# Graph network layer: neighbour sums, two-layer MLP, batch and layer normalisation

A Trainium2 kernel in raw Bass, and a series of changes to it. Each change is traced through the code, then its result is given.

Edges are cut into groups of 256, and twelve steps each take nine "C" windows and seven "G" windows. For a C window the tensor engine sums edge rows, split into three bf16 parts, into PSUM banks 4 to 7. It also counts source and target pairs in banks 0 to 2, from the scalar engine's `hit_l` and the vector engine's `hit_k`; the counts go to `cnt`, which later multiplies `xp`. For a G window the gpsimd engine gathers `x` rows onto the edge rows in `egat`, and the vector engine adds every window into `aggT`, which feeds the MLP and the normalisations. Counting semaphores order all engines, and a flag loaded from `wide` selects a general path.

## The inputs

The reference program's inputs, by name, type and shape:

~~~text
x: float32 [3125, 128]
src: int32 [53125]
dst: int32 [53125]
edge_attr_128: float32 [53125, 128]
L0_gnn_eps: float32 [1]
L0_gnn_W1: float32 [128, 256]
L0_gnn_b1: float32 [256]
L0_gnn_gamma: float32 [256]
L0_gnn_beta: float32 [256]
L0_gnn_W2: float32 [256, 128]
L0_gnn_b2: float32 [128]
~~~

## The kernel

This version passes the check below. Parts that the changes do not touch are left out, as marked.

~~~python
from contextlib import ExitStack
import concourse.bass as bass
from concourse import mybir
ALU = mybir.AluOpType
ACT = mybir.ActivationFunctionType
AX_X = mybir.AxisListType.X
F32 = mybir.dt.float32
F16 = mybir.dt.float16
BF16 = mybir.dt.bfloat16
I32 = mybir.dt.int32
P = 128
BANK = 512
LN_EPS = 1e-5
BN_EPS = 1e-5
ROWS = 2
GROUP = P * ROWS
WIN = 20
CHUNK = 3
STEPS_A = 12
ORDER = "CCGCGCCGCGCCGCGG"
LAG = 2
A_C = ORDER.count("C")
A_G = ORDER.count("G")
FILLS = ((3, 5), (5, 8), (8, 10), (10, 12))
B_C = 4
HALF = 4
RING = 4
RING_C = 3
SPARE = 72
PAD = 8192
PARTS = 3
def gnn_layer(nc, x, src, dst, edge, eps, w1, b1, gamma, beta, w2, b2, out):
    N, D = x.shape
    E = src.shape[0]
    H = w1.shape[1]
    HH = H // P
    NT = -(-N // P)
    NL = N - (NT - 1) * P
    NB = -(-N // BANK)
    Q = -(-E // (2 * GROUP))
    QW = 2 * GROUP
    QL = E - (Q - 1) * QW
    G = 2 * Q
    GL = E - (G - 1) * GROUP
    T = G * ROWS
    GC = STEPS_A * A_C
    GF = A_G
    CHUNKS = A_C // CHUNK
    STEP_W = A_C + A_G
    WA = GF
    WB = WA + STEPS_A * STEP_W
    GB = GC + GF + STEPS_A * A_G
    TILES = [-(-NT // (hi - lo)) for lo, hi in FILLS]
    NT_C = max(n * (hi - lo) for n, (lo, hi) in zip(TILES, FILLS))
    STARTS = [0] + [2 * ((lo * A_C * GROUP * N // E - SPARE // 2) // 2) for lo, hi in FILLS]
    CNT = 2 * -(-(-(-(GC - 1) * GROUP * N // E) + SPARE // 2 + WIN) // 2)
    SIZES = [hi - lo for lo, hi in zip(STARTS, STARTS[1:] + [CNT])]
    EARLY = list(range(STARTS[-1] // BANK))
    PLAIN = list(range(-(-CNT // BANK), NB - 1))
    BLOCKS = EARLY + PLAIN + list(range(len(EARLY), PLAIN[0])) + [NB - 1]
    LAST = 3
    KEYS = NT * WIN
    HJ = 2 * ROWS
    assert D == P and H == HH * P and GL > 0 and Q <= P and 4 * Q <= BANK and QW - QL <= GL
    assert A_G < G - GB < 2 * HALF + 2 and KEYS <= BANK and max(SIZES) <= BANK and NT == 4 * (NB - 1) + 1
    assert A_C == CHUNKS * CHUNK and A_C % RING_C == 0 and STEP_W % RING == 0 and HALF < A_G and RING_C < RING
    assert STEPS_A % 2 == 0 and ORDER[0] == "C" and CHUNKS > 1
    assert max(TILES) <= STEP_W and FILLS[-1][1] == STEPS_A and NT <= B_C * (G - GB - 1)
    place_c = [p for p in range(STEP_W) if ORDER[p] == "C"]
    place_g = [p for p in range(STEP_W) if ORDER[p] == "G"]
    def halves(n):
        return (0, HALF), (HALF, n)
    def width(b):
        return min(BANK, N - b * BANK)
    def rows_of(t):
        return NL if t == NT - 1 else P
    x_main = x[0:(NT - 1) * P, :].rearrange("(t p) d -> p t d", p=P)
    out_v = out[0:(NT - 1) * P, :].rearrange("(t p) d -> p t d", p=P)
    with ExitStack() as ctx:
        def sb(name, shape, dt=F32):
            return ctx.enter_context(nc.sbuf_tensor(name, shape, dt))
        def sem(name):
            return ctx.enter_context(nc.semaphore(name))
        big = sb("big", [P, NT_C * CNT // 2])
        at = [0]
        def part(n):
            v = big[:, at[0]:at[0] + n]
            at[0] += n
            assert at[0] <= NT_C * CNT // 2
            return v
        cnt = big[:, :].bitcast(F16).rearrange("p (t n) -> p t n", t=NT_C)
        cnt32 = big[:, :].rearrange("p (t n) -> p t n", t=NT_C)
        hT = part(HH * N).rearrange("p (h n) -> p h n", h=HH)
        oN = part(NT * D).rearrange("p (t d) -> p t d", d=D)
        hit_all = part(NB * BANK).rearrange("p (b n) -> p b n", b=NB)
        msg = part(ROWS * D).rearrange("p (j d) -> p j d", d=D)
        grow = part(ROWS * D).rearrange("p (j d) -> p j d", d=D)
        at[0] = 0
        srcf, dstf, dstm, keyf, lof = (part(QW)[0:Q, :] for _ in range(5))
        hiq, loq = (part(QW)[0:Q, :].bitcast(I32) for _ in range(2))
        xr = part(NT * D).rearrange("p (t d) -> p t d", d=D)
        T_SET = -(-at[0] // (CNT // 2))
        at[0] = 0
        xN = sb("xN", [P, NT, D])
        xp = sb("xp", [P, NT_C, PARTS, D], BF16)
        aggT = sb("aggT", [P, N + WIN])
        w1_sb = sb("w1_sb", [P, H])
        w2_sb = sb("w2_sb", [P, HH, D])
        col = sb("col", [P, 3, HH])
# ... lines 110 to 125 left out
        firsts_a = sb("firsts_a", [1, (STEPS_A + 1) * STEP_W], I32)
        gaps = sb("gaps", [P, 3, G])
        most = sb("most", [P, 4])
        TESTS = 8 + len(FILLS)
        bad = sb("bad", [P, TESTS + 1])
        tick = sb("tick", [P, 4])
        wide = sb("wide", [P, 1], I32)
        dcol = sb("dcol", [P, Q, HJ])
        rel = sb("rel", [P, T + 2 * HALF])
        key = sb("key", [P, T])
        nlo = sb("nlo", [P, Q, HJ])
        srci = sb("srci", [P, Q, HJ], I32)
        idx = sb("idx", [P, 2, A_G * ROWS], I32)
        ebuf = sb("ebuf", [P, CHUNKS, CHUNK, ROWS * D])
        erest = sb("erest", [P, CHUNKS, CHUNK, ROWS * D])
        elast = sb("elast", [P, CHUNKS, CHUNK, ROWS * D], BF16)
        egat = sb("egat", [P, A_G, ROWS * D])
        hit = sb("hit", [P, CHUNKS, CHUNK * ROWS, WIN], BF16)
        hit_f = sb("hit_f", [P, A_G, ROWS, WIN])
        hit_k = sb("hit_k", [P, RING_C, ROWS, KEYS], F16)
        far = sb("far", [P, RING_C, ROWS, P], F16)
        hit_l = sb("hit_l", [P, RING_C, ROWS, P], F16)
        bst = sb("bst", [P, HH, NB, 6])
        bag = sb("bag", [P, HH, 2])
        sd = sb("sd", [P, HH])
        rsd = sb("rsd", [P, HH])
        scl = sb("scl", [P, HH])
        ms = sb("ms", [P, HH])
        sft = sb("sft", [P, HH])
        epsc = sb("epsc", [P, 2])
        rl = sb("rl", [P, 2, BANK])
        lst = sb("lst", [P, NT, 6])
        lag = sb("lag", [P, NT, 2])
# ... lines 159 to 162 left out
        ps = ctx.enter_context(nc.psum_tensor("ps", [P, 8, BANK], F32))
        SUMS = RING
# ... lines 165 to 239 left out
        slot_loaded = [sem(f"slot_loaded{k}") for k in range(A_G)]
        def load_firsts(eng, name, i):
            regs = [eng.alloc_register(f"{name}{n}") for n in range(STEP_W)]
            eng.load(regs, firsts_a[0:1, bass.ds(i * STEP_W, STEP_W)])
            return [nc.snap(r, donate=True, min_val=0, max_val=CNT - WIN if ORDER[(n - LAG) % STEP_W] == "C" else N - 1)
                    for n, r in enumerate(regs)]
        def upper(v):
            return v.bitcast(BF16).rearrange("p (c two) -> p c two", two=2)[:, :, 1]
# ... lines 248 to 255 left out
        def _(sp):
# ... lines 257 to 262 left out
            def chunk(c, a):
                sp.dma_start(ebuf[:, a, :, :], edge_g[:, bass.ds(c * CHUNK, CHUNK), :]).then_inc(chunk_loaded[a], 16)
            def slot(g, k):
                sp.dma_start(egat[:, k, :], edge_g[:, bass.ds(g, 1), :].rearrange("p a c -> p (a c)")
                             ).then_inc(slot_loaded[k], 16)
            for k in range(GF):
                slot(GC + k, k)
# ... lines 270 to 273 left out
            with sp.If(flag != 0):
                def group(g):
                    sp.dma_start(ebuf[:, 0, 0, :], edge_g[:, g, :]).then_inc(gen_edges_loaded, 16)
                for a in range(CHUNKS):
                    sp.wait_ge(chunk_loaded[a], 16)
                for k in range(GF):
                    sp.wait_ge(slot_loaded[k], 16)
                group(0)
                with sp.Fori(1, G - 1) as g:
# ... lines 283 to 288 left out
            with sp.Else():
# ... lines 290 to 293 left out
                with sp.Fori(1, STEPS_A) as i:
                    for w in range(STEP_W):
# ... lines 296 to 299 left out
                        elif place_c.index(w) % CHUNK == CHUNK - 1:
                            a = place_c.index(w) // CHUNK
                            sp.wait_ge(window_summed, i * STEP_W + (WA - STEP_W + w + 1))
                            chunk(i * CHUNKS + a, a)
                sp.wait_ge(window_summed, WB - STEP_W + place_c[CHUNK - 1] + 1)
                chunk(STEPS_A * CHUNKS, 0)
                for n in range(G - 1 - GB):
                    k = n % A_G
                    sp.wait_ge(window_summed, WB - STEP_W + place_g[k] + 1 if n == k else WB + k + 1)
                    slot(GB + n, k)
                k = (G - 1 - GB) % A_G
                sp.wait_ge(window_summed, WB + k + 1)
                sp.dma_start(egat[tail_r:tail_r + 1, k, 0:D], tail_1).then_inc(tail_loaded, 16)
                sp.dma_start(egat[0:tail_r, k, :], tail_v).then_inc(tail_loaded, 16)
                sp.wait_ge(tail_loaded, 32)
                sp.sem_inc(slot_loaded[k], 16)
# ... lines 316 to 324 left out
        def _(pool):
            nc.gpsimd.memset(xN[:, NT - 1, :], 0.0).then_inc(x_padded, 1)
            nc.gpsimd.iota(diff[:, :], [[1, P]], base=0, channel_multiplier=-1,
                           allow_small_or_imprecise_dtypes=True).then_inc(constants_made, 1)
            nc.gpsimd.memset(ones[:, :], 1.0).then_inc(constants_made, 1)
            nc.gpsimd.iota(iota_w[:, :, :], [[0, HALF * ROWS], [1, WIN]], base=0, channel_multiplier=0,
                           allow_small_or_imprecise_dtypes=True).then_inc(constants_made, 1)
            nc.gpsimd.iota(iota_k[:, :], [[1, KEYS]], base=0, channel_multiplier=0,
                           allow_small_or_imprecise_dtypes=True).then_inc(constants_made, 1)
            nc.gpsimd.iota(iota_b[:, :], [[1, BANK]], base=0, channel_multiplier=0,
                           allow_small_or_imprecise_dtypes=True).then_inc(constants_made, 1)
            pool.wait_ge(path_known, 1)
            flag = pool.value_load(wide[0:1, 0:1], min_val=0, max_val=1)
            src_c = srci[:, :, :].rearrange("p q k -> p (q k)")
            def gather(to, ix, op=ALU.bypass):
                pool.sem_inc(gather_released, 1)
                return nc.gpsimd.indirect_dma_start(to, None, x[:, :], bass.IndirectOffsetOnAxis(ap=ix, axis=0),
                                                    compute_op=op)
            with pool.If(flag != 0):
                with pool.Fori(0, G) as g:
                    pool.wait_ge(gen_messages_made, g * 2)
                    nc.gpsimd.tensor_copy(idx[:, 0, 0:ROWS], src_c[:, bass.ds(g * ROWS, ROWS)]).then_inc(gen_indices_staged, 1)
                    pool.wait_ge(gen_indices_staged, g + 1)
                    for j in range(ROWS):
                        gather(grow[:, j, :], idx[:, 0, j:j + 1]).then_inc(gen_rows_gathered, 16)
                    pool.wait_ge(gen_rows_gathered, g * 32 + 32)
            with pool.Else():
                def fetch(s, a, n):
                    nc.gpsimd.tensor_copy(idx[:, a, 0:n * ROWS],
                                          src_c[:, bass.ds(s * (A_G * ROWS) + GC * ROWS, n * ROWS)]
                                          ).then_inc(indices_staged, 1)
                    pool.wait_ge(indices_staged, s + 1)
                    for k in range(n):
                        pool.wait_ge(slot_loaded[k], s * 16 + 16)
                        for j in range(ROWS):
                            m = k * ROWS + j
                            gather(egat[:, k, j * D:(j + 1) * D], idx[:, a, m:m + 1],
                                   ALU.add).then_inc(slot_gathered[k], 16)
                def fetched(s):
                    for k in range(A_G):
                        pool.wait_ge(slot_gathered[k], s * (16 * ROWS) + 16 * ROWS)
                for a in range(2):
                    fetch(a, a, A_G)
                with pool.Fori(1, (STEPS_A + 2) // 2) as i:
                    for a in range(2):
                        fetched(i * 2 + (a - 2))
                        fetch(i * 2 + a, a, A_G)
                fetched(STEPS_A)
                fetch(STEPS_A + 2, 0, G - GB - A_G)
            pool.wait_ge(x_turned, NB)
            pool.wait_ge(x_parts_made, 1)
            pool.wait_ge(x_rest_made, 1)
            pool.wait_ge(b2_ready, 2)
            nc.gpsimd.tensor_tensor(xN[:, :, :], xN[:, :, :], b2e[:, 0:D].unsqueeze(1).to_broadcast([P, NT, D]),
                                    ALU.add).then_inc(x_b2_added, 1)
        @block.scalar
        def _(act):
            act.dma_start(xN[:, 0:NT - 1, :], x_main).then_inc(x_loaded, 16)
            act.wait_ge(x_padded, 1)
            act.dma_start(xN[0:NL, NT - 1, :], x[(NT - 1) * P:N, :]).then_inc(x_loaded, 16)
            act.dma_start(row[0:1, 0:D], b2.unsqueeze(0)).then_inc(weights_loaded, 16)
# ... lines 386 to 388 left out
            for k, v in enumerate((b1, gamma, beta)):
                act.dma_start(col[:, k, :], v.rearrange("(h p) -> p h", p=P),
                              allow_slow_non_contiguous=True).then_inc(weights_loaded, 16)
            act.wait_ge(constants_made, 2)
            nc.scalar.activation(warm[0:1, 0:1], ones[0:1, 0:1], ACT.Sqrt).then_inc(table_warmed, 1)
            act.wait_ge(src_loaded, 32)
            act.wait_ge(src_padded, 1)
            nc.scalar.activation(srcf, srcq[:, :], ACT.Relu).then_inc(src_clipped, 1)
            nc.scalar.activation(dstm, srcq[:, :], ACT.Relu, scale=-1.0).then_inc(src_clipped, 1)
            act.wait_ge(x_loaded, 32)
            nc.scalar.activation(xp[:, 0:NT, 0, :], hi_x, ACT.Copy).then_inc(x_parts_made, 1)
            act.wait_ge(b2_ready, 2)
            for b in range(NB):
                act.wait_ge(x_turned, b + 1)
                nc.scalar.activation(aggT[:, b * BANK:b * BANK + width(b)], ps[:, b % 2, 0:width(b)], ACT.Copy,
                                     scale=b2e[:, D:D + 1]).then_inc(x_scaled, 1)
            act.wait_ge(x_rest_made, 1)
            nc.scalar.activation(xp[:, 0:NT, 1, :], hi_r, ACT.Copy).then_inc(x_parts_made, 1)
            act.wait_ge(path_known, 1)
            flag = act.value_load(wide[0:1, 0:1], min_val=0, max_val=1)
            with act.If(flag == 0):
                def distances(c, r):
                    for j in range(ROWS):
                        last = nc.scalar.activation(far[:, r, j, :], iota_k[:, 0:P], ACT.Abs,
                                                    bias=nlo_c[:, bass.ds(c * ROWS + j, 1)])
                    last.then_inc(distances_made, 1)
                def places(c, r):
                    act.wait_ge(distances_made, c + 1)
                    nc.scalar.activation(hit_l[:, r, :, :], far[:, r, :, :], ACT.Relu, bias=ones[:, 0:1],
                                         scale=-1.0).then_inc(place_hits_made, 1)
                def store(i, m, first):
                    act.wait_ge(counts_made, i * A_C + (m + 1 + RING_C))
                    act.wait_ge(counts_stored, i * A_C + (m + 1))
                    nc.scalar.activation(cnt[:, 0:NT, bass.ds(first + 1, WIN - 1)],
                                         ps[:, m % RING_C, 0:KEYS].rearrange("p (t n) -> p t n", n=WIN)[:, :, 1:WIN],
                                         ACT.Copy).then_inc(counts_stored, 1)
                nlo_c = nlo[:, :, :].rearrange("p q k -> p (q k)")
                act.wait_ge(constants_made, 4)
                act.wait_ge(slots_made, 5)
                for c in range(RING_C - 1):
                    distances(c, c)
                act.wait_ge(place_hits_made, 1)
                for c in range(RING_C - 1):
                    places(c, c)
                act.wait_ge(firsts_ordered, STEP_W)
                with act.Fori(0, STEPS_A) as i:
                    for m in range(A_C):
                        c = i * A_C + (m + RING_C - 1)
                        r = (m + RING_C - 1) % RING_C
                        act.wait_ge(place_hits_made, i * A_C + (m + 1))
                        distances(c, r)
                        if m == 0:
                            firsts = load_firsts(act, "first_act", i)
                        else:
                            store(i, m - 1, firsts[place_c[m - 1] + LAG])
                        act.wait_ge(counts_made, i * A_C + (m + RING_C))
                        places(c, r)
                    store(i, A_C - 1, firsts[place_c[A_C - 1] + LAG])
            act.wait_ge(x_parts_made, PARTS)
            for n in range(NB * HH):
                b, h = BLOCKS[n // HH], n % HH
                act.wait_ge(hidden_made, n + 1)
                nc.scalar.activation(hT[:, h, b * BANK:b * BANK + width(b)], ps[:, n % RING_C, 0:width(b)],
                                     ACT.Identity, bias=col[:, 0, h:h + 1]).then_inc(hidden_stored, 1)
            act.wait_ge(hidden_moments_made, HH)
            nc.scalar.activation(sd[:, :], bag[:, :, 1], ACT.Sqrt, bias=epsc[:, 0:1]).then_inc(deviation_made, 1)
            act.wait_ge(scale_steps, 4)
            for b in range(NB):
                hb = hT[:, 0, b * BANK:b * BANK + width(b)]
                nc.scalar.activation(hb, hb, ACT.Relu, scale=scl[:, 0:1], bias=sft[:, 0:1]).then_inc(relu_half0_made, 1)
            for b in range(NB + 1):
                if b < NB:
# ... lines 461 to 463 left out
                    nc.scalar.activation(lsd[0:r, t0:t1], lag[0:r, t0:t1, 1], ACT.Sqrt,
                                         bias=epsc[0:r, 1:2]).then_inc(row_deviations_made, 1)
                if b > 0:
                    t0, t1 = 4 * b - 4, min(4 * b, NT)
                    r = rows_of(t1 - 1)
                    act.wait_ge(row_shifts_made, b)
                    for t in range(t0, t1):
                        k = (t - t0) * D
                        nc.scalar.activation(oN[0:r, t, :], ps[0:r, (b + 3) % 8, k:k + D], ACT.Identity,
                                             scale=lrs[0:r, t:t + 1], bias=lnb[0:r, t:t + 1]).then_inc(rows_normalised, 1)
        @block.tensor
        def _(pe):
            pe.wait_ge(constants_made, 2)
            pe.wait_ge(ends_spread, 4)
            nc.tensor.matmul(ps[:, 2, 0:4 * Q], ones[0:Q, :], endd[:, :, :].rearrange("q k r -> q (k r)"),
                             start=True, stop=True).then_inc(ends_shared, 1)
            pe.wait_ge(ident_made, 1)
            for n, (a, need, count) in enumerate(((srcf, src_clipped, 1), (dstm, dst_rows_made, 2), (keyf, dst_rows_made, 3), (lof, src_rows_made, 3))):
                pe.wait_ge(need, count)
                v = a.rearrange("q (h p j) -> q h j p", h=2, j=ROWS)
                for k in range(HJ):
                    last = nc.tensor.transpose(ps[:, 3 + n, k * Q:(k + 1) * Q], v[:, k // ROWS, k % ROWS, :],
                                               ident[0:Q, 0:Q])
                last.then_inc(rows_turned, 1)
            pe.wait_ge(weights_loaded, 112)
            nc.tensor.matmul(ps[:, 7, 0:D + 1], ones[0:1, :], row[0:1, :], start=True, stop=True).then_inc(b2_shared, 1)
            pe.wait_ge(x_loaded, 32)
            for b in range(NB):
                if b >= 2:
                    pe.wait_ge(x_scaled, b - 1)
                for t in range(4 * b, min(4 * b + 4, NT)):
                    r = rows_of(t)
                    k = (t - 4 * b) * P
                    last = nc.tensor.transpose(ps[:, b % 2, k:k + r], xN[0:r, t, :], ident[0:r, 0:r])
                last.then_inc(x_turned, 1)
            pe.wait_ge(path_known, 1)
            flag = pe.value_load(wide[0:1, 0:1], min_val=0, max_val=1)
# ... lines 501 to 503 left out
            FIRST_H = len(EARLY) * HH
            def hidden(n0, n1):
                for n in range(n0, n1):
                    b, h = BLOCKS[n // HH], n % HH
                    pe.wait_ge(sums_complete, n // HH + 1)
                    if n >= RING_C:
                        pe.wait_ge(hidden_stored, n - RING_C + 1)
                    nc.tensor.matmul(ps[:, n % RING_C, 0:width(b)], w1_sb[:, h * P:(h + 1) * P],
                                     aggT[:, b * BANK:b * BANK + width(b)], start=True,
                                     stop=True).then_inc(hidden_made, 1)
            with pe.If(flag != 0):
                pe.wait_ge(constants_made, 5)
                for b in range(NB):
                    last = nc.tensor.matmul(ps[:, b, :], zeros[:, :], iota_b[:, :], start=True, stop=False,
                                            skip_group_check=True)
                last.then_inc(gen_products_made, 1)
                with pe.Fori(0, G) as g:
                    for j in range(ROWS):
                        pe.wait_ge(gen_hits_made, g * ROWS + j + 1)
                        for b in range(NB):
                            last = nc.tensor.matmul(ps[:, b, :], msg[:, j, :], hit_all[:, b, :], start=False,
                                                    stop=False, skip_group_check=True)
                        last.then_inc(gen_products_made, 1)
                for b in range(NB):
                    last = nc.tensor.matmul(ps[:, b, :], zeros[:, :], iota_b[:, :], start=False, stop=True,
                                            skip_group_check=True)
                last.then_inc(gen_products_made, 1)
                pe.wait_ge(sums_complete, NB)
                hidden(0, FIRST_H)
            with pe.Else():
                def gathered(w, bank, k, landed):
                    pe.wait_ge(window_added, w + 1)
                    pe.wait_ge(slot_gathered[k], landed)
                    for j in range(ROWS):
                        last = nc.tensor.matmul(ps[:, SUMS + bank, 0:WIN], egat[:, k, j * D:(j + 1) * D],
                                                hit_f[:, k, j, :], start=(j == 0), stop=(j == ROWS - 1))
                    last.then_inc(window_summed, 1)
                def multiply(t, f, first=False, done=False):
                    for n in range(PARTS):
                        last = nc.tensor.matmul(ps[:, RING_C, 0:SIZES[f]],
                                                xp[:, bass.ds(t, 1), n, :].rearrange("p a d -> p (a d)"),
                                                cnt[:, bass.ds(t, 1), STARTS[f]:STARTS[f] + SIZES[f]
                                                    ].rearrange("p a n -> p (a n)"),
                                                start=(first and n == 0), stop=(done and n == PARTS - 1),
                                                skip_group_check=True)
                    if done:
                        last.then_inc(block_multiplied, 1)
# ... lines 551 to 554 left out
                def step_a(i, f=None, first=False):
                    for w in range(STEP_W):
                        n = i * STEP_W + (WA + w)
                        bank = (WA + w) % RING
                        t = -1 if f is None else w - STEP_W + TILES[f] if first else w
                        if first and t == 0:
                            pe.wait_ge(first_counts_added, i * A_C + RING_C)
                            if f:
                                pe.wait_ge(block_added, f)
                        if f is not None and 0 <= t < TILES[f]:
                            multiply(i * TILES[f] + (t - FILLS[f][0] * TILES[f]), f, first and t == 0,
                                     t == TILES[f] - 1)
                        if ORDER[w] == "G":
                            k = place_g.index(w)
                            if k % HALF == 0:
                                pe.wait_ge(half_hits_made, i * 2 + (k // HALF + 3))
                            gathered(n, bank, k, i * (16 * ROWS) + 2 * 16 * ROWS)
                            continue
                        m = place_c.index(w)
                        a = m // CHUNK
                        if m % CHUNK == 0:
                            pe.wait_ge(chunk_hits_made, i * CHUNKS + (a + 1))
                            pe.wait_ge(edge_parts_made, i * CHUNKS + (a + 1))
                            pe.wait_ge(chunk_loaded[a], i * 16 + 16)
                        pe.wait_ge(window_added, n + 1)
                        for j in range(ROWS):
                            d = slice(j * D, (j + 1) * D)
                            parts = (upper(ebuf[:, a, m % CHUNK, d]), upper(erest[:, a, m % CHUNK, d]),
                                     elast[:, a, m % CHUNK, d])
                            for q, e in enumerate(parts):
                                last = nc.tensor.matmul(ps[:, SUMS + bank, 0:WIN], e, hit[:, a, (m % CHUNK) * ROWS + j, :],
                                                        start=(j == 0 and q == 0),
                                                        stop=(j == ROWS - 1 and q == PARTS - 1))
                        last.then_inc(window_summed, 1)
                        pe.wait_ge(key_hits_made, i * A_C + (m + 1))
                        pe.wait_ge(place_hits_made, i * A_C + (m + 2))
                        pe.wait_ge(first_counts_added, i * A_C + (m + 1))
                        for j in range(ROWS):
                            last = nc.tensor.matmul(ps[:, m % RING_C, 0:KEYS], hit_l[:, m % RING_C, j, :],
                                                    hit_k[:, m % RING_C, j, :], start=(j == 0), stop=(j == ROWS - 1))
                        last.then_inc(counts_made, 1)
# ... lines 596 to 638 left out
        def _(dve):
# ... lines 640 to 730 left out
            dve.wait_ge(slots_made, 5)
            dve.wait_ge(constants_made, 5)
            flag = dve.value_load(wide[0:1, 0:1], min_val=0, max_val=1)
            with dve.If(flag != 0):
                dc = dcol[:, :, :].rearrange("p q k -> p (q k)")
                with dve.Fori(0, G) as g:
                    dve.wait_ge(gen_edges_loaded, g * 16 + 16)
                    dve.wait_ge(gen_rows_gathered, g * 32 + 32)
                    for j in range(ROWS):
                        dve.wait_ge(gen_products_made, g * ROWS + (j + 1))
                        nc.vector.tensor_tensor(msg[:, j, :], ebuf[:, 0, 0, j * D:(j + 1) * D], grow[:, j, :],
                                                ALU.add).then_inc(gen_messages_made, 1)
                        for b in range(NB):
                            last = nc.vector.tensor_scalar(hit_all[:, b, :], iota_b[:, :], float(b * BANK),
                                                           dc[:, bass.ds(g * ROWS + j, 1)], ALU.add, ALU.is_equal)
                        dve.wait_ge(gen_messages_made, g * ROWS + (j + 1))
                        last.then_inc(gen_hits_made, 1)
                dve.wait_ge(gen_products_made, G * ROWS + 2)
                for b in range(NB):
                    v = aggT[:, b * BANK:b * BANK + width(b)]
                    nc.vector.tensor_tensor(v, v, ps[:, b, 0:width(b)], ALU.add).then_inc(sums_complete, 1)
            with dve.Else():
                def hits(g, to, n):
                    r = rel[:, bass.ds(g * ROWS, n * ROWS)]
                    return nc.vector.tensor_tensor(to, iota_w[:, 0:n * ROWS, :],
                                                   r.unsqueeze(2).to_broadcast([P, n * ROWS, WIN]), ALU.is_equal)
                def hits_c(c, a):
                    hits(c * CHUNK, hit[:, a, :, :], CHUNK).then_inc(chunk_hits_made, 1)
                def hits_g(g, half, n):
                    k0, k1 = halves(n)[half]
                    hits(g + k0, hit_f[:, k0:k1, :, :].rearrange("p k j n -> p (k j) n"), k1 - k0).then_inc(half_hits_made, 1)
                def hits_k(c, r):
                    for j in range(ROWS):
                        last = nc.vector.tensor_scalar(hit_k[:, r, j, :], iota_k[:, :], key[:, bass.ds(c * ROWS + j, 1)],
                                                       None, ALU.is_equal)
                    last.then_inc(key_hits_made, 1)
                def flat(v):
                    return v.rearrange("p k d -> p (k d)")
                def rest_c(a, landed):
                    dve.wait_ge(chunk_loaded[a], landed)
                    e = flat(ebuf[:, a, :, :])
                    nc.vector.tensor_tensor(flat(erest[:, a, :, :]), e, upper(e), ALU.subtract).then_inc(edge_rest_made, 1)
                def last_c(a, made):
                    e = flat(erest[:, a, :, :])
                    dve.wait_ge(edge_rest_made, made)
                    nc.vector.tensor_tensor(flat(elast[:, a, :, :]), e, upper(e), ALU.subtract).then_inc(edge_parts_made, 1)
                def add_to(first, w, bank):
                    dve.wait_ge(window_summed, w + 1)
                    dve.wait_ge(window_added, w + RING)
                    v = aggT[:, bass.ds(first, WIN)]
                    nc.vector.tensor_tensor(v, v, ps[:, SUMS + bank, 0:WIN], ALU.add).then_inc(window_added, 1)
                def add_window(w, bank, g):
                    add_to(dve.value_load(lowi[0:1, bass.ds(g, 1)], min_val=0, max_val=N - 1), w, bank)
                def add_first(c, r, first):
                    dve.wait_ge(counts_stored, c + 2)
                    v = cnt[:, 0:NT, bass.ds(first, 1)]
                    nc.vector.tensor_tensor(v, v, ps[:, r, 0:KEYS].rearrange("p (t n) -> p t n", n=WIN)[:, :, 0:1],
                                            ALU.add).then_inc(first_counts_added, 1)
                g0 = GC + GF
                nc.vector.memset(tick[:, 1:2], 0.0).then_inc(window_added, RING)
# ... lines 791 to 812 left out
                nc.vector.memset(tick[:, 3:4], 0.0).then_inc(counts_stored, 1)
                nc.vector.memset(tick[:, 0:1], 0.0).then_inc(place_hits_made, 1)
                for c in range(2):
                    hits_k(c, c)
                dve.wait_ge(x_parts_made, PARTS)
                nc.vector.memset(cnt32[:, 0:T_SET, 0:1], 0.0).then_inc(first_counts_added, RING_C)
                nc.vector.memset(cnt32[:, 0:T_SET, (CNT - SPARE) // 2:CNT // 2], 0.0).then_inc(counts_made, RING_C)
                for k in range(HALF, GF - LAG):
                    add_window(k, k % RING, GC + k)
                def add_block(f, done):
                    dve.wait_ge(block_multiplied, sum(hi - lo for lo, hi in FILLS[:f + 1]) + f // len(FILLS))
                    dve.wait_ge(window_added, done)
                    v = aggT[:, STARTS[f]:STARTS[f] + SIZES[f]]
                    nc.vector.tensor_tensor(v, v, ps[:, RING_C, 0:SIZES[f]], ALU.add).then_inc(block_added, 1)
                def step_a(i, name):
                    for w in range(STEP_W):
                        if ORDER[w] == "C":
                            m = place_c.index(w)
                            dve.wait_ge(counts_made, i * A_C + (m + RING_C))
                            hits_k(i * A_C + (m + 2), (m + 2) % RING_C)
                        if w == 0:
                            rest_c(1, i * 16 + 16)
                            firsts = load_firsts(dve, name, i)
                        add_to(firsts[w], i * STEP_W + (WA + w - LAG), (WA + w - LAG) % RING)
                        if w == LAG:
                            hits_g(i * A_G + g0, 1, A_G)
                        if ORDER[w] == "G":
                            k = place_g.index(w)
                            if k == HALF:
                                hits_g(i * A_G + (g0 + A_G), 0, A_G)
                            if w >= STEP_W - LAG:
                                m = A_C + w - STEP_W
                                add_first(i * A_C + m, m % RING_C, firsts[place_c[m] + LAG])
                            continue
                        if m >= LAG:
                            add_first(i * A_C + (m - LAG), (m - LAG) % RING_C, firsts[place_c[m - LAG] + LAG])
                        a = m // CHUNK + 1
                        c = i * CHUNKS + a
                        if m % CHUNK == 0 and m > 0:
                            rest_c(a % CHUNKS, i * 16 + 16 * (1 + a // CHUNKS))
                        if m % CHUNK == 1:
                            last_c(a % CHUNKS, c + 1)
                            hits_c(c, a % CHUNKS)
                steps = [0] + [hi for lo, hi in FILLS]
                for f in range(len(FILLS)):
                    with dve.Fori(steps[f], steps[f + 1]) as i:
                        step_a(i, f"first_dve{f}")
                    add_block(f, steps[f + 1] * STEP_W + WA - LAG + RING)
                dve.wait_ge(block_added, len(FILLS))
                nc.vector.memset(tick[:, 3:4], 0.0).then_inc(sums_complete, len(EARLY))
                for w in range(WB - LAG, G):
# ... lines 864 to 874 left out
                    if w == WB + G - GB - A_G - 1:
                        hits(GB + A_G, hit_f[:, 0:G - GB - A_G, :, :].rearrange("p k j n -> p (k j) n"),
                             G - GB - A_G).then_inc(half_hits_made, 1)
                dve.wait_ge(window_added, G + RING)
                nc.vector.memset(tick[:, 1:2], 0.0).then_inc(sums_complete, 1)
# ... lines 880 to 895 left out
            for b in range(NB):
                r = rl[:, b % 2, 0:width(b)]
                hb = hT[:, 1, b * BANK:b * BANK + width(b)]
                if b >= 2:
                    dve.wait_ge(relu_half1_made, b - 1)
                nc.vector.tensor_scalar(r, hb, scl[:, 1:2], sft[:, 1:2], ALU.mult, ALU.add).then_inc(half1_scaled, 1)
                dve.wait_ge(half1_scaled, b + 1)
                nc.vector.tensor_scalar(hb, r, 0.0, None, ALU.max).then_inc(relu_half1_made, 1)
# ... lines 904 to 922 left out
_INS = ["x", "src", "dst", "edge_attr_128", "L0_gnn_eps", "L0_gnn_W1", "L0_gnn_b1", "L0_gnn_gamma",
        "L0_gnn_beta", "L0_gnn_W2", "L0_gnn_b2"]
def kernel(**inputs):
# ... lines 926 to 931 left out
    for name in _INS:
        a = _np.ascontiguousarray(inputs[name])
        arrays[f"in_{name}_dram"] = a
        args.append(nc.dram_tensor(f"in_{name}_dram", a.shape, _mybir.dt.from_np(a.dtype), kind="ExternalInput").ap())
    out = nc.dram_tensor("out_0_dram", tuple(inputs["x"].shape), _mybir.dt.float32, kind="ExternalOutput").ap()
# ... lines 937 to 940 left out
~~~

## The check

Each version is built for the chip and then run in the instruction-level simulator with its race detector on. The run must end, and the outputs must be finite and agree with the reference within bounds. A version can fail by a data race (a PSUM bank conflict among them), a semaphore race, a deadlock, NaN or inf, wrong values, a read of memory that it has not written, or a refusal by the build. The simulator fills memory that was never written with NaN and refuses most reads of bytes that still belong to an earlier tile.

## Change 1, to the kernel above

This one passes the check and is taken as given; a later change starts from it.

~~~diff
--- before.py
+++ after.py
@@ -94,7 +94,6 @@
         oN = part(NT * D).rearrange("p (t d) -> p t d", d=D)
         hit_all = part(NB * BANK).rearrange("p (b n) -> p b n", b=NB)
         msg = part(ROWS * D).rearrange("p (j d) -> p j d", d=D)
-        grow = part(ROWS * D).rearrange("p (j d) -> p j d", d=D)
         at[0] = 0
         srcf, dstf, dstm, keyf, lof = (part(QW)[0:Q, :] for _ in range(5))
         hiq, loq = (part(QW)[0:Q, :].bitcast(I32) for _ in range(2))
@@ -140,10 +139,11 @@
         erest = sb("erest", [P, CHUNKS, CHUNK, ROWS * D])
         elast = sb("elast", [P, CHUNKS, CHUNK, ROWS * D], BF16)
         egat = sb("egat", [P, A_G, ROWS * D])
+        grow = sb("grow", [P, ROWS, D])
         hit = sb("hit", [P, CHUNKS, CHUNK * ROWS, WIN], BF16)
         hit_f = sb("hit_f", [P, A_G, ROWS, WIN])
         hit_k = sb("hit_k", [P, RING_C, ROWS, KEYS], F16)
-        far = sb("far", [P, RING_C, ROWS, P], F16)
+        far = sb("far", [P, ROWS, P], F16)
         hit_l = sb("hit_l", [P, RING_C, ROWS, P], F16)
         bst = sb("bst", [P, HH, NB, 6])
         bag = sb("bag", [P, HH, 2])
@@ -407,14 +407,15 @@
             act.wait_ge(path_known, 1)
             flag = act.value_load(wide[0:1, 0:1], min_val=0, max_val=1)
             with act.If(flag == 0):
-                def distances(c, r):
+                def places(c, r, made):
                     for j in range(ROWS):
-                        last = nc.scalar.activation(far[:, r, j, :], iota_k[:, 0:P], ACT.Abs,
+                        if j == 0:
+                            act.wait_ge(place_hits_made, made)
+                        last = nc.scalar.activation(far[:, j, :], iota_k[:, 0:P], ACT.Abs,
                                                     bias=nlo_c[:, bass.ds(c * ROWS + j, 1)])
                     last.then_inc(distances_made, 1)
-                def places(c, r):
-                    act.wait_ge(distances_made, c + 1)
-                    nc.scalar.activation(hit_l[:, r, :, :], far[:, r, :, :], ACT.Relu, bias=ones[:, 0:1],
+                    act.wait_ge(distances_made, made)
+                    nc.scalar.activation(hit_l[:, r, :, :], far[:, :, :], ACT.Relu, bias=ones[:, 0:1],
                                          scale=-1.0).then_inc(place_hits_made, 1)
                 def store(i, m, first):
                     act.wait_ge(counts_made, i * A_C + (m + 1 + RING_C))
@@ -423,26 +424,17 @@
                                          ps[:, m % RING_C, 0:KEYS].rearrange("p (t n) -> p t n", n=WIN)[:, :, 1:WIN],
                                          ACT.Copy).then_inc(counts_stored, 1)
                 nlo_c = nlo[:, :, :].rearrange("p q k -> p (q k)")
-                act.wait_ge(constants_made, 4)
                 act.wait_ge(slots_made, 5)
                 for c in range(RING_C - 1):
-                    distances(c, c)
-                act.wait_ge(place_hits_made, 1)
-                for c in range(RING_C - 1):
-                    places(c, c)
+                    places(c, c, c + 1)
                 act.wait_ge(firsts_ordered, STEP_W)
                 with act.Fori(0, STEPS_A) as i:
+                    firsts = load_firsts(act, "first_act", i)
                     for m in range(A_C):
-                        c = i * A_C + (m + RING_C - 1)
-                        r = (m + RING_C - 1) % RING_C
-                        act.wait_ge(place_hits_made, i * A_C + (m + 1))
-                        distances(c, r)
-                        if m == 0:
-                            firsts = load_firsts(act, "first_act", i)
-                        else:
+                        if m >= 1:
                             store(i, m - 1, firsts[place_c[m - 1] + LAG])
                         act.wait_ge(counts_made, i * A_C + (m + RING_C))
-                        places(c, r)
+                        places(i * A_C + (m + RING_C - 1), (m + RING_C - 1) % RING_C, i * A_C + (m + RING_C))
                     store(i, A_C - 1, firsts[place_c[A_C - 1] + LAG])
             act.wait_ge(x_parts_made, PARTS)
             for n in range(NB * HH):
~~~

## Change 2, on top of change 1

This one passes the check and is taken as given; later changes start from it.

~~~diff
--- before.py
+++ after.py
@@ -64,7 +64,6 @@
     assert D == P and H == HH * P and GL > 0 and Q <= P and 4 * Q <= BANK and QW - QL <= GL
     assert A_G < G - GB < 2 * HALF + 2 and KEYS <= BANK and max(SIZES) <= BANK and NT == 4 * (NB - 1) + 1
     assert A_C == CHUNKS * CHUNK and A_C % RING_C == 0 and STEP_W % RING == 0 and HALF < A_G and RING_C < RING
-    assert STEPS_A % 2 == 0 and ORDER[0] == "C" and CHUNKS > 1
     assert max(TILES) <= STEP_W and FILLS[-1][1] == STEPS_A and NT <= B_C * (G - GB - 1)
     place_c = [p for p in range(STEP_W) if ORDER[p] == "C"]
     place_g = [p for p in range(STEP_W) if ORDER[p] == "G"]
@@ -817,14 +816,12 @@
                     v = aggT[:, STARTS[f]:STARTS[f] + SIZES[f]]
                     nc.vector.tensor_tensor(v, v, ps[:, RING_C, 0:SIZES[f]], ALU.add).then_inc(block_added, 1)
                 def step_a(i, name):
+                    firsts = load_firsts(dve, name, i)
                     for w in range(STEP_W):
                         if ORDER[w] == "C":
                             m = place_c.index(w)
                             dve.wait_ge(counts_made, i * A_C + (m + RING_C))
                             hits_k(i * A_C + (m + 2), (m + 2) % RING_C)
-                        if w == 0:
-                            rest_c(1, i * 16 + 16)
-                            firsts = load_firsts(dve, name, i)
                         add_to(firsts[w], i * STEP_W + (WA + w - LAG), (WA + w - LAG) % RING)
                         if w == LAG:
                             hits_g(i * A_G + g0, 1, A_G)
@@ -840,7 +837,7 @@
                             add_first(i * A_C + (m - LAG), (m - LAG) % RING_C, firsts[place_c[m - LAG] + LAG])
                         a = m // CHUNK + 1
                         c = i * CHUNKS + a
-                        if m % CHUNK == 0 and m > 0:
+                        if m % CHUNK == 0:
                             rest_c(a % CHUNKS, i * 16 + 16 * (1 + a // CHUNKS))
                         if m % CHUNK == 1:
                             last_c(a % CHUNKS, c + 1)
~~~

## Change 3, on top of change 2

~~~diff
--- before.py
+++ after.py
@@ -133,7 +133,7 @@
         key = sb("key", [P, T])
         nlo = sb("nlo", [P, Q, HJ])
         srci = sb("srci", [P, Q, HJ], I32)
-        idx = sb("idx", [P, 2, A_G * ROWS], I32)
+        idx = sb("idx", [P, 2, HALF * ROWS], I32)
         ebuf = sb("ebuf", [P, CHUNKS, CHUNK, ROWS * D])
         erest = sb("erest", [P, CHUNKS, CHUNK, ROWS * D])
         elast = sb("elast", [P, CHUNKS, CHUNK, ROWS * D], BF16)
@@ -348,28 +348,35 @@
                         gather(grow[:, j, :], idx[:, 0, j:j + 1]).then_inc(gen_rows_gathered, 16)
                     pool.wait_ge(gen_rows_gathered, g * 32 + 32)
             with pool.Else():
-                def fetch(s, a, n):
-                    nc.gpsimd.tensor_copy(idx[:, a, 0:n * ROWS],
-                                          src_c[:, bass.ds(s * (A_G * ROWS) + GC * ROWS, n * ROWS)]
-                                          ).then_inc(indices_staged, 1)
-                    pool.wait_ge(indices_staged, s + 1)
-                    for k in range(n):
-                        pool.wait_ge(slot_loaded[k], s * 16 + 16)
-                        for j in range(ROWS):
-                            m = k * ROWS + j
-                            gather(egat[:, k, j * D:(j + 1) * D], idx[:, a, m:m + 1],
-                                   ALU.add).then_inc(slot_gathered[k], 16)
-                def fetched(s):
-                    for k in range(A_G):
-                        pool.wait_ge(slot_gathered[k], s * (16 * ROWS) + 16 * ROWS)
-                for a in range(2):
-                    fetch(a, a, A_G)
-                with pool.Fori(1, (STEPS_A + 2) // 2) as i:
-                    for a in range(2):
-                        fetched(i * 2 + (a - 2))
-                        fetch(i * 2 + a, a, A_G)
-                fetched(STEPS_A)
-                fetch(STEPS_A + 2, 0, G - GB - A_G)
+                def stage(g, a, n, count):
+                    nc.gpsimd.tensor_copy(idx[:, a, 0:n * ROWS], src_c[:, bass.ds(g * ROWS, n * ROWS)]).then_inc(indices_staged, 1)
+                    pool.wait_ge(indices_staged, count)
+                def rows(a, k, loaded):
+                    pool.wait_ge(slot_loaded[k], loaded)
+                    for j in range(ROWS):
+                        n = (k - a * HALF) * ROWS + j
+                        gather(egat[:, k, j * D:(j + 1) * D], idx[:, a, n:n + 1], ALU.add).then_inc(slot_gathered[k], 16)
+                def landed(k, done):
+                    pool.wait_ge(slot_gathered[k], done * 16 * ROWS)
+                for a, (k0, k1) in enumerate(halves(GF)):
+                    stage(GC + k0, a, k1 - k0, a + 1)
+                for a, (k0, k1) in enumerate(halves(GF)):
+                    for k in range(k0, k1):
+                        rows(a, k, 16)
+                g0 = GC + GF
+                with pool.Fori(1, STEPS_A + 2) as i:
+                    for a, (k0, k1) in enumerate(halves(A_G)):
+                        for k in range(k0, k1):
+                            landed(k, i)
+                        stage(i * A_G + (g0 - A_G + k0), a, k1 - k0, i * 2 + (a + 1))
+                        for k in range(k0, k1):
+                            rows(a, k, i * 16 + 16)
+                n = G - GB - A_G
+                for k in range(HALF):
+                    landed(k, STEPS_A + 2)
+                stage(GB + A_G, 0, n, 2 * STEPS_A + 5)
+                for k in range(n):
+                    rows(0, k, (STEPS_A + 3) * 16)
             pool.wait_ge(x_turned, NB)
             pool.wait_ge(x_parts_made, 1)
             pool.wait_ge(x_rest_made, 1)
~~~

The change stages gather indices by halves of a step instead of by whole steps, and shrinks each row of `idx` to `HALF * ROWS` entries. Two things are to be checked: whether every gather that reads a half of `idx` has landed before `stage` rewrites it, and whether the counts awaited on `slot_loaded`, `slot_gathered` and `indices_staged` match the fills through the final partial one.

In the loop, slots 0 to 3 read `idx[:, 0]` and slots 4 to 6 read `idx[:, 1]`. The index `(k - a * HALF) * ROWS + j` reaches 7 and 5, inside eight entries. Ahead of each `stage`, `landed(k, i)` waits for 32 * i on every slot of that half. Each slot gets two gathers of 16 per fill, so this is the full total of fills 0 to i - 1; the Trainium skill's "DMA: Bandwidth & Descriptors" takes the full increment as data landed. No gather still reads the half being rewritten.

`indices_staged` gets two posts for fill 0, then `i * 2 + (a + 1)` up to 28 at i = 13, and the last `stage` awaits 29. Fill i awaits `slot_loaded` i * 16 + 16. `G` is even, `GB` is 199 and the assert bounds the difference between 7 and 10, so `G` is 208 and n is 2. The final fill is number 14: `landed(k, STEPS_A + 2)` covers 14 fills on slots 0 to 3, and slots 0 and 1 await 240, their fifteenth load.

Verdict: it passes the check.

Result: the version passed the check.

## Change 4, on top of change 2

~~~diff
--- before.py
+++ after.py
@@ -64,6 +64,7 @@
     assert D == P and H == HH * P and GL > 0 and Q <= P and 4 * Q <= BANK and QW - QL <= GL
     assert A_G < G - GB < 2 * HALF + 2 and KEYS <= BANK and max(SIZES) <= BANK and NT == 4 * (NB - 1) + 1
     assert A_C == CHUNKS * CHUNK and A_C % RING_C == 0 and STEP_W % RING == 0 and HALF < A_G and RING_C < RING
+    assert STEPS_A % 2 == 0
     assert max(TILES) <= STEP_W and FILLS[-1][1] == STEPS_A and NT <= B_C * (G - GB - 1)
     place_c = [p for p in range(STEP_W) if ORDER[p] == "C"]
     place_g = [p for p in range(STEP_W) if ORDER[p] == "G"]
@@ -348,28 +349,35 @@
                         gather(grow[:, j, :], idx[:, 0, j:j + 1]).then_inc(gen_rows_gathered, 16)
                     pool.wait_ge(gen_rows_gathered, g * 32 + 32)
             with pool.Else():
-                def fetch(s, a, n):
-                    nc.gpsimd.tensor_copy(idx[:, a, 0:n * ROWS],
-                                          src_c[:, bass.ds(s * (A_G * ROWS) + GC * ROWS, n * ROWS)]
-                                          ).then_inc(indices_staged, 1)
-                    pool.wait_ge(indices_staged, s + 1)
-                    for k in range(n):
-                        pool.wait_ge(slot_loaded[k], s * 16 + 16)
-                        for j in range(ROWS):
-                            m = k * ROWS + j
-                            gather(egat[:, k, j * D:(j + 1) * D], idx[:, a, m:m + 1],
-                                   ALU.add).then_inc(slot_gathered[k], 16)
-                def fetched(s):
-                    for k in range(A_G):
-                        pool.wait_ge(slot_gathered[k], s * (16 * ROWS) + 16 * ROWS)
-                for a in range(2):
-                    fetch(a, a, A_G)
-                with pool.Fori(1, (STEPS_A + 2) // 2) as i:
-                    for a in range(2):
-                        fetched(i * 2 + (a - 2))
-                        fetch(i * 2 + a, a, A_G)
-                fetched(STEPS_A)
-                fetch(STEPS_A + 2, 0, G - GB - A_G)
+                def stage(g, a, n, count):
+                    nc.gpsimd.tensor_copy(idx[:, a, 0:n * ROWS], src_c[:, bass.ds(g * ROWS, n * ROWS)]).then_inc(indices_staged, 1)
+                    pool.wait_ge(indices_staged, count)
+                def rows(a, k, loaded):
+                    pool.wait_ge(slot_loaded[k], loaded)
+                    for j in range(ROWS):
+                        n = (k - a * HALF) * ROWS + j
+                        gather(egat[:, k, j * D:(j + 1) * D], idx[:, a, n:n + 1], ALU.add).then_inc(slot_gathered[k], 16)
+                def landed(k, done):
+                    pool.wait_ge(slot_gathered[k], done * 16 * ROWS)
+                for a, (k0, k1) in enumerate(halves(GF)):
+                    stage(GC + k0, a, k1 - k0, a + 1)
+                for a, (k0, k1) in enumerate(halves(GF)):
+                    for k in range(k0, k1):
+                        rows(a, k, 16)
+                g0 = GC + GF
+                with pool.Fori(1, STEPS_A + 2) as i:
+                    for a, (k0, k1) in enumerate(halves(A_G)):
+                        for k in range(k0, k1):
+                            landed(k, i)
+                        stage(i * A_G + (g0 - A_G + k0), a, k1 - k0, i * 2 + (a + 1))
+                        for k in range(k0, k1):
+                            rows(a, k, i * 16 + 16)
+                n = G - GB - A_G
+                for k in range(HALF):
+                    landed(k, STEPS_A + 2)
+                stage(GB + A_G, 0, n, 2 * STEPS_A + 5)
+                for k in range(n):
+                    rows(0, k, (STEPS_A + 3) * 16)
             pool.wait_ge(x_turned, NB)
             pool.wait_ge(x_parts_made, 1)
             pool.wait_ge(x_rest_made, 1)
~~~

The change stages gather indices by halves of a step instead of by whole steps, leaves the size of `idx` alone, and asserts that `STEPS_A` is even. Two things are to be checked: whether the group offsets and `slot_loaded` counts agree for every fill through the final partial one, and whether the `landed` waits cover every gather reading a half of `idx` before it is restaged.

`GC` is 108 and `g0` is 115, so `stage(i * A_G + (g0 - A_G + k0), ...)` starts at group 108 + 7i + k0, and slot k receives the sources of group 108 + 7i + k. The sync engine's `slot(GC + k, k)` loads the same groups for fill 0. At i = 13 the groups are 199 + k, matching `slot(GB + n, k)` for n below 7. `G` is 208, the even number that the assert allows, so n is 2: `stage(GB + A_G, 0, n, ...)` starts at 206, loaded into slot 0 at n = 7, and 207 is the tail in slot 1. Fill i awaits i * 16 + 16, and fill 14 awaits 240, its slot's fifteenth load.

Half 0 of `idx` serves slots 0 to 3 and half 1 serves slots 4 to 6. Each fill posts 32 to `slot_gathered[k]` through two gathers, and `landed(k, i)` awaits 32 * i on each slot of the half before its `stage`. The last `stage` rewrites half 0 after four waits for 14 * 32, covering fills 0 to 13. Every earlier reader has landed.

Verdict: it passes the check.

Result: the version passed the check.

## Change 5, on top of change 2

~~~diff
--- before.py
+++ after.py
@@ -64,6 +64,7 @@
     assert D == P and H == HH * P and GL > 0 and Q <= P and 4 * Q <= BANK and QW - QL <= GL
     assert A_G < G - GB < 2 * HALF + 2 and KEYS <= BANK and max(SIZES) <= BANK and NT == 4 * (NB - 1) + 1
     assert A_C == CHUNKS * CHUNK and A_C % RING_C == 0 and STEP_W % RING == 0 and HALF < A_G and RING_C < RING
+    assert STEPS_A % 2 == 0
     assert max(TILES) <= STEP_W and FILLS[-1][1] == STEPS_A and NT <= B_C * (G - GB - 1)
     place_c = [p for p in range(STEP_W) if ORDER[p] == "C"]
     place_g = [p for p in range(STEP_W) if ORDER[p] == "G"]
@@ -837,7 +838,7 @@
                             add_first(i * A_C + (m - LAG), (m - LAG) % RING_C, firsts[place_c[m - LAG] + LAG])
                         a = m // CHUNK + 1
                         c = i * CHUNKS + a
-                        if m % CHUNK == 0:
+                        if m % CHUNK == 0 and m > 0:
                             rest_c(a % CHUNKS, i * 16 + 16 * (1 + a // CHUNKS))
                         if m % CHUNK == 1:
                             last_c(a % CHUNKS, c + 1)
~~~

The change adds the condition `m > 0` to the `rest_c` call in the vector engine's `step_a` and asserts that `STEPS_A` is even. Two things are to be checked: whether `edge_rest_made` reaches the count that each `last_c` awaits, and whether every chunk of `erest` is computed from its current `ebuf` data before the tensor engine multiplies it.

`rest_c` in `step_a` is now reached at m = 3 and 6 only, while `last_c` is called at m = 1, 4 and 7 and awaits 3i + 2, 3i + 3 and 3i + 4. Chunk 0, handled ahead of the steps, supplies one post. In step 0 at `m == 1`, `last_c(1, 2)` needs a second one at `dve.wait_ge(edge_rest_made, made)`. The next post is that of `rest_c(2, 16)` at m = 3, w = 5, which lies behind this wait in the same engine's queue. The vector engine waits for itself.

`erest` slot 1 is written by `rest_c` with `a` equal to 1, which only `m == 0` gives, so chunk 1 is never computed. That second fault stays unreached, because the wait comes first. By w = 1 `window_added` holds 4 plus windows 0 to 6, which is 11; the tensor engine's window 11 at w = 4 asks for 12. `counts_made` stops at 3 + 3, and the scalar engine's store of count 3 asks for 7. Both depend on the parked vector engine, so the circle is closed.

Verdict: it deadlocks.

Result: the version deadlocked.

~~~text
DeadlockException: Deadlock detected!
simulate(): machine quiescent with 6 timeline(s) still parked — deadlock:
  Core 0: DVE waits for an instruction of its own.
  The program has branches, so an instruction said to be still to come may never run.
  Core 0: DVE is stuck at I-3946 (TensorTensor, kernel.py:768): edge_rest_made (Sem178) is 1 and must be >= 2. DVE I-4056 (TensorTensor, kernel.py:764) would add 1, but comes 33 instructions after this wait, on the same engine; 7 more instructions would add to it.
  Core 0: ACT is stuck at I-892 (EventSemaphore, just before kernel.py:423): counts_made (Sem137) is 6 and must be >= 7. PE I-1328 (Matmult, kernel.py:585) adds 1 on each pass of its loop, and PE is stuck in that loop at I-1379; 80 more instructions would add to it.
[cut]
~~~
